# A change to a kernel

A Trainium2 kernel in raw Bass. Each change is traced through the code before it is run; then its result is given, and at the end why.

## The inputs

The reference program's inputs, by name, type and shape:

~~~text
x: float32 [6250, 256]
src: int32 [100000]
dst: int32 [100000]
edge_weight: float32 [100000]
L0_gnn_W0: float32 [256, 256]
L0_gnn_b0: float32 [256]
L0_gnn_g0: float32 [256]
L0_gnn_beta0: float32 [256]
L0_gnn_W1: float32 [256, 256]
L0_gnn_b1: float32 [256]
L0_gnn_g1: float32 [256]
L0_gnn_beta1: float32 [256]
L0_ffn_Wr: float32 [256, 8]
L0_ffn_br: float32 [8]
L0_ffn_ln_g: float32 [8, 256]
L0_ffn_ln_b: float32 [8, 256]
L0_ffn_W1: float32 [8, 256, 1024]
L0_ffn_b1: float32 [8, 1024]
L0_ffn_W2: float32 [8, 1024, 256]
L0_ffn_b2: float32 [8, 256]
L1_gnn_W_self: float32 [256, 256]
L1_gnn_b_self: float32 [256]
L1_gnn_W_msg: float32 [256, 256]
L1_gnn_b_msg: float32 [256]
L1_gnn_ln_gamma: float32 [256]
L1_gnn_ln_beta: float32 [256]
L1_ffn_attention_mask: float32 [8, 1, 1, 512]
L1_ffn_wr: float32 [256, 1]
L1_ffn_br: float32 [1]
L1_ffn_w1: float32 [256, 1024]
L1_ffn_b1: float32 [1024]
L1_ffn_w2: float32 [1024, 256]
L1_ffn_b2: float32 [256]
~~~

## The kernel

This version passes the check below. Parts that the changes do not touch are left out, as marked.

~~~python
from contextlib import ExitStack
import numpy as np
import concourse.bass as bass
from concourse import mybir
ALU = mybir.AluOpType
ACT = mybir.ActivationFunctionType
# ... lines 7 to 12 stand in the diff
N = 6250
D = 256
KB = D // P
H = 1024
HB = H // P
NT = -(-N // P)
LAST = N - (NT - 1) * P
E = 100000
EC = 784
EROWS = E // EC
ETAIL = E - EROWS * EC
EU = 8
GROUPS = 4
SU = GROUPS * EU
NCH = -(-((E + NT * (P - 1)) // P) // SU) * SU
QW = NCH + SU
# ... lines 29 to 37 stand in the diff
MOE_TILES = (TOP * N + EX * (FT - 1)) // FT
KEEP = N // 2 - 1
MOD_TILES = -(-KEEP // FT)
EPS = 1e-5
# ... lines 42 to 47 stand in the diff
        self.eng, self.sem, self.n, self.base = eng, sem, 0, 0
    def done(self, ins):
        ins.then_inc(self.sem, 1)
        self.n += 1
    def settle(self, but=0):
        self.eng.wait_ge(self.sem, self.base + self.n - but)
    def link(self, ins):
        self.done(ins)
        self.settle()
    def enter(self, i, per):
        self.start, self.per, self.base = self.n, per, i * per
    def leave(self, iterations):
        assert self.n - self.start == self.per, (self.n - self.start, self.per)
        self.n, self.base = self.start + iterations * self.per, 0
class PoolWait:
# ... lines 63 to 66 left out
    def __call__(self, sem, value, before):
        self.pool.wait_ge(self.sem, before + 1)
        self.pool.wait_ge(sem, value)
# ... lines 70 to 75 left out
class Program:
    def __init__(self, nc, ctx):
        self.nc, self.ctx, self.names, self.stage = nc, ctx, 0, ""
    def sb(self, name, shape, dt=F32, ctx=None):
        return (ctx or self.ctx).enter_context(self.nc.sbuf_tensor(self.stage + name, shape, dt))
    def ps(self, name, shape, ctx):
        return ctx.enter_context(self.nc.psum_tensor(self.stage + name, shape, F32))
    def sem(self, name, ctx):
        return self.nc.alloc_semaphore(self.stage + name)
def sort_edges_and_normalize(p, io, dram):
    nc = p.nc
    with ExitStack() as ctx:
        key = [p.sb(f"key{k}", [P, EC], I32, ctx) for k in range(2)]
        weight = p.weight1
        win_i = p.sb("win_i", [P, EC], I32, ctx)
        win = p.sb("win", [P, EC], BF16, ctx)
        mask = p.sb("mask", [P, 2, EC], BF16, ctx)
        ones_row = p.sb("ones_row", [P, EC], BF16, ctx)
        pos = p.sb("pos", [P, EC], F32, ctx)
        pos_i = p.sb("pos_i", [P, EC], I32, ctx)
        lane = p.sb("lane", [P, EC], I32, ctx)
        local = p.sb("local_sh", [P, EC], I32, ctx)
        addr = [p.sb("addr0", [P, EC], I32, ctx), p.addr1]
        rec = [p.sb("rec0", [P, EC], I32, ctx), p.rec1]
        count = p.sb("count", [P, NT], F32, ctx)
        room = p.acc[:].rearrange("p t d -> p (t d)")
        fill = room[:, 0:2 * QW].bitcast(I32)
        zero = room[:, 2 * QW:2 * QW + 4 * D]
        wload = room[:, 2 * QW + 4 * D:2 * QW + 4 * D + 4 * KB * D].rearrange("p (k b d) -> p k b d", k=4, b=KB)
        slot_addr = p.sb("slot_addr", [P, SSTEP], I32, ctx)
# ... lines 106 to 114 stand in the diff
        s_const, s_keys0, s_keys1, s_keyfill = s("s_const"), s("s_keys0"), s("s_keys1"), s("s_keyfill")
        s_dve, s_pe, s_addr, s_fill, s_prefill = s("s_dve"), s("s_pe"), s("s_addr"), s("s_fill"), s("s_prefill")
        s_zero, s_xpad, s_x, s_xn, s_xnout = (
            s("s_zero"), s("s_xpad"), s("s_x"), s("s_xn"), s("s_xnout"))
        s_slot = [s(f"s_slot{h}") for h in range(SGROUPS)]
# ... lines 120 to 125 stand in the diff
        def _(pool):
            c = Chain(pool, s_pool)
            c.done(nc.gpsimd.memset(p.ident[:], 0.0))
            c.done(nc.gpsimd.memset(p.before[:], 1.0))
# ... lines 130 to 132 left out
            c.done(nc.gpsimd.iota(p.chunk_no[:], [[1, NCH]], base=0, channel_multiplier=0,
# ... lines 134 to 140 left out
                                    pattern=[[-1, P]], channel_multiplier=1).then_inc(s_const, 1)
            nc.gpsimd.affine_select(out=p.before[:], in_=p.before[:], compare_op=ALU.is_gt, fill=0.0, base=0,
                                    pattern=[[1, P]], channel_multiplier=-1).then_inc(s_const, 1)
            nc.gpsimd.affine_select(out=p.upto[:], in_=p.upto[:], compare_op=ALU.is_ge, fill=0.0, base=0,
# ... lines 145 to 151 stand in the diff
                        pool.indirect_dma_start(
                            dram["table0"], bass.IndirectOffsetOnAxis(ap=slot_addr[:, u:u + 1], axis=0),
# ... lines 154 to 160 stand in the diff
                act.dma_start(wload[:, k, :, :], weights[k].rearrange("(b p) d -> p b d", p=P)).then_inc(s_wload, 16)
            for k in range(4):
                for kb in range(KB):
                    n = k * KB + kb
                    act.wait_ge(s_wT, n + 1)
                    nc.scalar.activation(p.wT[:, k, kb, :], psw[n % 2][:, 0:D], ACT.Copy).then_inc(s_wcopied, 1)
            def fill_slots(h, c0):
# ... lines 168 to 174 stand in the diff
                        fill_slots(h, h * SE)
                with act.Fori(a // SSTEP + (n == 0), b_ // SSTEP) as i:
# ... lines 177 to 182 stand in the diff
            sp.wait_ge(s_keyfill, 2)
            for k, (name, sem) in enumerate((("src", s_keys0), ("dst", s_keys1))):
                sp.dma_start(key[k][0:EROWS, :], io[name][0:EROWS * EC].rearrange("(p c) -> p c", c=EC)).then_inc(sem, 16)
                sp.dma_start(key[k][EROWS:EROWS + 1, 0:ETAIL],
                             io[name][EROWS * EC:E].rearrange("(a c) -> a c", a=1)).then_inc(sem, 16)
            sp.wait_ge(s_keyfill, 3)
            sp.dma_start(weight[0:EROWS, :], io["edge_weight"][0:EROWS * EC].rearrange("(p c) -> p c", c=EC)).then_inc(s_keys1, 16)
            sp.dma_start(weight[EROWS:EROWS + 1, 0:ETAIL],
                         io["edge_weight"][EROWS * EC:E].rearrange("(a c) -> a c", a=1)).then_inc(s_keys1, 16)
            sp.wait_ge(s_fill, 1)
            sp.dma_start(dram["table0"].rearrange("(p q) a -> p (q a)", p=P), fill[:, 0:QW]).then_inc(s_prefill, 16)
# ... lines 194 to 199 left out
            for name in ("moe_in", "moe_out", "mod_in", "mod_out"):
                flat = dram[name].rearrange("(g r) d -> g (r d)", r=4)
                total = flat.shape[0]
                first = 0 if name.endswith("in") else total - P // 4
                for g in range(first, total, P):
# ... lines 205 to 208 left out
            sp.wait_ge(s_xnout, 16 * STEPS)
            small = 0
            with nc.allow_non_contiguous_dma("small parameters"):
                for dst, source in p.small:
                    sp.dma_start(dst, source).then_inc(s_small, 16)
                    small += 1
            sp.wait_ge(s_small, 16 * small)
            sp.wait_ge(s_zero, 1 + 16 * zeros)
        @block.tensor
        def _(pe):
            pe.wait_ge(s_const, 3)
            pe.wait_ge(s_wload, 64)
            for k in range(4):
                for kb in range(KB):
                    n = k * KB + kb
                    if n >= 2:
                        pe.wait_ge(s_wcopied, n - 1)
                    for jb in range(KB):
                        last = nc.tensor.transpose(psw[n % 2][:, jb * P:(jb + 1) * P],
                                                   wload[:, k, jb, kb * P:(kb + 1) * P], p.ident[:])
# ... lines 229 to 237 stand in the diff
            nc.vector.memset(fill, NONE << KEYBITS).then_inc(s_fill, 1)
            nc.vector.memset(xb[:, NT - 1, :], 0.0).then_inc(s_xpad, 1)
            nc.vector.memset(zero, 0.0).then_inc(s_zero, 1)
            c.done(nc.vector.memset(p.ones[:], 1.0))
            c.done(nc.vector.memset(p.eps[:], EPS))
            c.done(nc.vector.memset(ones_row[:], 1.0))
# ... lines 244 to 249 stand in the diff
                c.done(nc.vector.tensor_scalar(local[:], mine[:], P - 1, KEYBITS, ALU.bitwise_and,
                                               ALU.logical_shift_left))
                c.done(nc.vector.memset(pos[:], 0.0))
                c.settle()
                c.done(nc.vector.tensor_copy(win[:], win_i[:]))
                c.link(nc.vector.tensor_tensor(rec[k][:], local[:], other[:], ALU.bitwise_or))
                with dve.Fori(0, STEPS) as i:
                    c.enter(i, U)
                    for u in range(U):
# ... lines 259 to 262 left out
                            c.settle()
                        c.done(nc.vector.tensor_scalar(mask[:, u % 2, :], win[:], p.iota[:, tile], None, ALU.is_equal,
                                                       ALU.add, accum_out=count[:, tile]))
                c.leave(STEPS)
                c.settle()
                nc.vector.tensor_copy(b.count[:], count[:]).then_inc(b.s_count, 1)
                b.starts(dve, c, k, 7, P)
                for first, end in PARTS if k == 0 else ((0, EC),):
                    part = slice(first, end)
                    with dve.Fori(0, STEPS) as i:
                        c.enter(i, 5 * U)
                        def make_mask(u):
                            c.done(nc.vector.tensor_scalar(mask[:, u % 2, part], win[:, part],
                                                           p.iota[:, bass.ds(U * i + u, 1)], None, ALU.is_equal))
                        make_mask(0)
                        for u in range(U):
                            start = b.start[:, bass.ds(U * i + u, 1)]
# ... lines 280 to 285 stand in the diff
                                c.done(nc.vector.tensor_tensor(pos[:, part], pos[:, part], product[:, (u - 1) % 2, part],
                                                               ALU.add))
                            c.settle(but=(u > 0) + (u + 1 < U))
# ... lines 289 to 294 stand in the diff
                    c.leave(STEPS)
                    c.link(nc.vector.tensor_scalar(rank[:, 0, part], win[:, part], float(NT), float(1 << 24), ALU.is_ge,
                                                   ALU.mult))
                    c.link(nc.vector.tensor_tensor(pos[:, part], pos[:, part], rank[:, 0, part], ALU.add))
# ... lines 299 to 308 stand in the diff
                    norm.take(flat(xb[:, bass.ds(U * i + u, 1), :]), U * i + u).then_inc(s_dve, 1)
            c.n += NT
# ... lines 311 to 316 stand in the diff
        tag = f"n{p.names}"
        p.names += 1
        self.stats = p.sb(tag + "stats", [P, NT, 6], F32, ctx)
        self.mean = p.sb(tag + "mean", [P, NT], F32, ctx)
        self.half = p.sb(tag + "half", [P, NT], F32, ctx)
# ... lines 322 to 327 left out
    def finish(self, dve, c):
        v, st = self.p.nc.vector, self.stats
        c.done(v.tensor_tensor(self.mean[:], st[:, :, 1], st[:, :, 4], ALU.add))
        c.done(v.tensor_tensor(self.half[:], st[:, :, 1], st[:, :, 4], ALU.subtract))
        c.done(v.tensor_tensor(self.var[:], st[:, :, 2], st[:, :, 5], ALU.add))
        c.settle()
        c.done(v.tensor_scalar(self.mean[:], self.mean[:], 0.5, None, ALU.mult))
        c.done(v.tensor_tensor(self.half[:], self.half[:], self.half[:], ALU.mult))
        c.done(v.tensor_scalar(self.var[:], self.var[:], 4.0 / D, None, ALU.mult))
        c.settle()
        c.link(v.tensor_tensor(self.var[:], self.var[:], self.half[:], ALU.add))
        v.tensor_scalar(self.var[:], self.var[:], 0.25, None, ALU.mult).then_inc(self.s_var, 1)
        dve.wait_ge(self.s_std, 1)
        c.link(v.reciprocal(self.rstd[:], self.rstd[:]))
    def apply(self, dve, buf, out, sem):
        with dve.Fori(0, STEPS) as i:
            for u in range(U):
                t = bass.ds(U * i + u, 1)
                self.p.nc.vector.tensor_scalar(flat(out[:, t, :]), flat(buf[:, t, 0:D]), self.mean[:, t],
                                               self.rstd[:, t], ALU.subtract, ALU.mult).then_inc(sem, 1)
# ... lines 348 to 352 left out
def send_steps(sp, made, dram, buf, sem):
    with sp.Fori(0, STEPS) as i:
# ... lines 355 to 357 left out
class Binning:
    def __init__(self, p, ctx, bins, chunks):
# ... lines 360 to 370 left out
        self.ps = p.ps(tag + "ps", [P, 512], ctx)
        self.psrow = p.ps(tag + "psrow", [P, 1024], ctx)
        self.s_count = p.sem(tag + "s_count", ctx)
        self.s_sums = p.sem(tag + "s_sums", ctx)
        self.s_whole = p.sem(tag + "s_whole", ctx)
# ... lines 376 to 378 left out
    def products(self, pe, k, count, s_count):
        p, nc, B = self.p, self.p.nc, self.bins
        pe.wait_ge(s_count, k + 1)
        nc.tensor.matmul(self.ps[:, 0:B], p.before[:], self.count[:], start=True, stop=True)
        nc.tensor.matmul(self.ps[:, 64:64 + B], p.ones[:], self.count[:], start=True, stop=True)
        nc.tensor.matmul(self.ps[0:B, 128:129], self.count[:], p.ones[:, 0:1], start=True, stop=True).then_inc(self.s_sums, 1)
        pe.wait_ge(self.s_whole, k + 1)
        nc.tensor.matmul(self.ps[0:B, 192:193], p.upto[0:B, 0:B], self.full[0:B, B:B + 1],
                         start=True, stop=True).then_inc(self.s_cum, 1)
        pe.wait_ge(self.s_ended, k + 1)
        for a in range(0, self.chunks, 512):
            n = min(512, self.chunks - a)
            last = nc.tensor.matmul(self.psrow[0:1, a:a + n], p.ones[0:B, 0:1], self.ended[0:B, a:a + n],
                                    start=True, stop=True)
        last.then_inc(self.s_row, 1)
    def starts(self, dve, c, k, shift, chunk):
# ... lines 395 to 399 left out
        c.done(nc.vector.tensor_copy(self.start[:], self.ps[:, 0:B]))
        c.done(nc.vector.tensor_scalar(self.total[:, 0:B], self.ps[:, 64:64 + B], float(chunk - 1), None, ALU.add))
        c.done(nc.vector.tensor_scalar(self.total[0:B, B:B + 1], self.ps[0:B, 128:129], float(chunk - 1), None, ALU.add))
        c.settle()
        c.link(nc.vector.tensor_copy(self.total_i[:], self.total[:, 0:B + 1]))
        c.link(nc.vector.tensor_single_scalar(self.total_i[:], self.total_i[:], shift, ALU.arith_shift_right))
        c.link(nc.vector.tensor_copy(self.full[:], self.total_i[:]))
        nc.vector.tensor_tensor_scan(self.cum[:], self.onesb[:], self.full[:, 0:B], 0.0,
                                     ALU.mult, ALU.add).then_inc(self.s_whole, 1)
        dve.wait_ge(self.s_whole, k + 1)
        c.link(nc.vector.tensor_tensor(self.cum[:], self.cum[:], self.full[:, 0:B], ALU.subtract))
        c.link(nc.vector.tensor_scalar(self.cum[:], self.cum[:], float(chunk), -1.0, ALU.mult, ALU.add))
        c.link(nc.vector.tensor_tensor(self.start[:], self.start[:], self.cum[:], ALU.add))
    def table(self, dve, c, k, row):
        p, nc, B, M = self.p, self.p.nc, self.bins, self.chunks
        dve.wait_ge(self.s_cum, k + 1)
        c.link(nc.vector.tensor_copy(self.total[0:B, B + 1:B + 2], self.ps[0:B, 192:193]))
        nc.vector.tensor_scalar(self.ended[0:B, :], p.chunk_no[0:B, 0:M], self.total[0:B, B + 1:B + 2], None,
                                ALU.is_ge).then_inc(self.s_ended, 1)
        dve.wait_ge(self.s_row, k + 1)
        c.link(nc.vector.tensor_scalar(row[0:1, 0:M], self.psrow[0:1, 0:M], float(B - 1), None, ALU.min))
def unpack_table(p, table, fields):
    nc = p.nc
    with ExitStack() as ctx:
        raw = p.sb(f"raw{fields}", [P, QW, fields], I32, ctx)
        loc_i = p.sb(f"loc_i{fields}", [P, QW], I32, ctx)
        s_raw, s_dve = p.sem("s_raw", ctx), p.sem("s_dve", ctx)
        block = ctx.enter_context(nc.Block())
        @block.sync
        def _(sp):
            sp.dma_start(raw[:], table.rearrange("(p q) a -> p q a", p=P)).then_inc(s_raw, 16)
        @block.vector
# ... lines 432 to 437 stand in the diff
                c.done(nc.vector.tensor_copy(p.edge_weight[:], raw[:, :, 1].bitcast(F32)))
            c.settle()
            c.link(nc.vector.tensor_copy(p.edge_local[:], loc_i[:]))
def sum_over_edges(p, source, order, weighted):
    nc = p.nc
    with ExitStack() as ctx:
# ... lines 444 to 446 left out
        sums = [p.ps(f"sums{i}", [P, 512], ctx) for i in range(4)]
# ... lines 448 to 452 left out
        STEPE = NCH // SU
        @block.scalar
        def _(act):
            def fill(h, c0):
                nc.scalar.activation(row_slot[:, h * EU:(h + 1) * EU], p.edge_row[:, bass.ds(c0, EU)],
                                     ACT.Copy).then_inc(s_rows[h], 1)
            for h in range(GROUPS):
                fill(h, h * EU)
            with act.Fori(0, STEPE) as i:
# ... lines 462 to 465 left out
        def _(pool):
            pool.wait_ge(s_ready, 2)
            ready = PoolWait(p, pool, s_idle)
            with pool.Fori(0, STEPE) as i:
# ... lines 470 to 476 left out
        def _(pe):
            pe.wait_ge(s_ready, 2)
            with pe.Fori(0, STEPE) as i:
# ... lines 480 to 488 left out
        def _(dve):
# ... lines 490 to 495 left out
            def build(n, c):
                if weighted:
                    ins = nc.vector.tensor_scalar(onehot[:, n % 4, :], p.iota[:], p.edge_local[:, bass.ds(c, 1)],
                                                  p.edge_weight[:, bass.ds(c, 1)], ALU.is_equal, ALU.mult)
                else:
                    ins = nc.vector.tensor_scalar(onehot[:, n % 4, :], p.iota[:], p.edge_local[:, bass.ds(c, 1)],
                                                  None, ALU.is_equal)
# ... lines 503 to 505 left out
            with dve.Fori(0, STEPE) as i:
                for n in range(SU):
                    if n % EU == 0:
                        _, tile_regs = nc.values_load_multi_w_load_instructions(
                            p.tile_of[order][0:1, bass.ds(SU * i + n, EU)], (mybir.EngineType.DVE,), min_val=0,
# ... lines 511 to 517 left out
class Project:
    def __init__(self, p, ctx, rhs, cols, put, take, then):
# ... lines 520 to 523 left out
        self.spare = p.sb("pr_spare", [P, 6], F32, ctx)
        self.ps_flip = [p.ps(f"pr_psflip{i}", [P, 512], ctx) for i in range(4)]
        self.ps_out = [p.ps(f"pr_psout{i}", [P, 512], ctx) for i in range(4)]
        self.s_put, self.s_flip, self.s_copied, self.s_out, self.s_taken = (
            p.sem(f"pr_{x}", ctx) for x in ("s_put", "s_flip", "s_copied", "s_out", "s_taken"))
    def steps(self, eng, tile):
        with eng.Fori(0, STEPS - 1) as i:
# ... lines 531 to 533 left out
        self.i = STEPS - 1
        for u in range(U):
            tile(U * (STEPS - 1) + u, u, U - 1 - u)
    PUT, FLIP = 4, 2
    def dve(self, dve, c):
# ... lines 539 to 543 left out
        for k in range(3):
            p.nc.vector.memset(self.spare[:, k:k + 1], 0.0).then_inc(self.s_taken, 1)
        for t in range(self.PUT):
            put(t, t)
        def tile(t, u, more):
            if u == 0 and follows:
                if isinstance(self.i, int):
                    c.leave(STEPS - 1)
# ... lines 552 to 563 left out
    def pe(self, pe):
        nc, n = self.p.nc, len(self.rhs)
        def flip(t, u):
            pe.wait_ge(self.s_put, n * t + n)
            pe.wait_ge(self.s_copied, t + 1)
            for k in range(n):
                for kb in range(KB):
                    last = nc.tensor.transpose(self.ps_flip[BANK[u]][:, (k * KB + kb) * P:(k * KB + kb + 1) * P],
# ... lines 572 to 575 left out
        def tile(t, u, more):
# ... lines 577 to 580 left out
            for k in range(n):
                for kb in range(KB):
                    last = nc.tensor.matmul(self.ps_out[BANK[u]][:, 0:self.cols],
                                            self.flip[:, u, (k * KB + kb) * P:(k * KB + kb + 1) * P],
                                            self.rhs[k][kb], start=(k + kb == 0), stop=(k == n - 1 and kb == KB - 1))
            last.then_inc(self.s_out, 1)
        self.steps(pe, tile)
    def act(self, act):
        nc, n = self.p.nc, len(self.rhs)
        for k in range(3):
            nc.scalar.activation(self.spare[:, 3 + k:4 + k], self.p.eps[:], ACT.Copy).then_inc(self.s_copied, 1)
        def tile(t, u, more):
            act.wait_ge(self.s_flip, t + 1)
            nc.scalar.activation(self.flip[:, u, :], self.ps_flip[BANK[u]][:, 0:n * D], ACT.Copy).then_inc(self.s_copied, 1)
        self.steps(act, tile)
class SecondScatter:
    def __init__(self, p, ctx, first, end):
        self.p, self.first, self.end = p, first, end
        self.addr = p.sb("sc_addr", [P, SSTEP], I32, ctx)
        self.rec = p.sb("sc_rec", [P, SSTEP, 2], I32, ctx)
        self.s_idle = p.sem("sc_s_idle", ctx)
        self.s_slot = [p.sem(f"sc_s_slot{h}", ctx) for h in range(SGROUPS)]
        self.s_sent = [p.sem(f"sc_s_sent{h}", ctx) for h in range(SGROUPS)]
    def run(self, pool):
        p = self.p
        ready = PoolWait(p, pool, self.s_idle)
        def fill(h, step):
            slots, columns = slice(h * SE, (h + 1) * SE), bass.ds(SSTEP * step + h * SE, SE)
            for out, value in ((self.addr[:, slots], p.addr1[:, columns]),
                               (self.rec[:, slots, 0], p.rec1[:, columns]),
                               (self.rec[:, slots, 1].bitcast(F32), p.weight1[:, columns])):
                p.nc.gpsimd.tensor_copy(out, value).then_inc(self.s_slot[h], 1)
        def send(h):
            for u in range(h * SE, (h + 1) * SE):
                pool.indirect_dma_start(p.table1, bass.IndirectOffsetOnAxis(ap=self.addr[:, u:u + 1], axis=0),
                                        self.rec[:, u, :], None, bounds_check=P * QW - 1,
                                        oob_is_err=False).then_inc(self.s_sent[h], 16)
        for h in range(SGROUPS):
            fill(h, self.first)
            pool.wait_ge(self.s_slot[h], 3)
            send(h)
        with pool.Fori(0, self.end - self.first - 1) as i:
            for h in range(SGROUPS):
                ready(self.s_sent[h], 16 * SE * i + 16 * SE, 2 * (SGROUPS * i + h))
                pool.wait_ge(self.s_idle, 2 * (SGROUPS * i + h) + 2)
                fill(h, self.first + 1 + i)
                ready(self.s_slot[h], 3 * i + 6, 2 * (SGROUPS * i + h) + 1)
                send(h)
        for h in range(SGROUPS):
            pool.wait_ge(self.s_sent[h], 16 * SE * (self.end - self.first))
def gnn_dense(p, wk, biases, gamma, beta, func, residual, copy, scatters):
    nc, v = p.nc, p.nc.vector
    mean_of_edges = len(wk) == 1
    with ExitStack() as ctx:
# ... lines 635 to 637 left out
        def put(t, slots):
            a, x = flat(p.acc[:, bass.ds(t, 1), 0:D]), flat(p.xb[:, bass.ds(t, 1), :])
            if mean_of_edges:
                return [v.scalar_tensor_tensor(out=slots[0], in0=a, scalar=deg[:, bass.ds(t, 1)], in1=x,
                                               op0=ALU.mult, op1=ALU.add)]
# ... lines 643 to 647 left out
        pr = Project(p, ctx, [[p.wT[:, k, kb, :] for kb in range(KB)] for k in wk], D, put, take, then)
# ... lines 649 to 661 left out
        def _(dve):
# ... lines 663 to 672 left out
            def center(t, u):
                v.scalar_tensor_tensor(out=centered[:, u, :], in0=flat(p.acc[:, bass.ds(t, 1), 0:D]),
                                       scalar=norm.mean[:, bass.ds(t, 1)], in1=gamma[:], op0=ALU.subtract,
                                       op1=ALU.mult).then_inc(s_centered, 1)
            def scale(t, u):
                dve.wait_ge(s_centered, t + 1)
                v.scalar_tensor_tensor(out=scaled[:, u, :], in0=centered[:, u, :], scalar=norm.rstd[:, bass.ds(t, 1)],
                                       in1=beta[:], op0=ALU.mult, op1=ALU.add).then_inc(s_scaled, 1)
            center(0, 0)
            center(1, 1)
            scale(0, 0)
            def tile(t, u, more):
                x = flat(p.acc[:, bass.ds(t, 1), 0:D])
                if more >= 1:
                    scale(t + 1, (u + 1) % U)
# ... lines 688 to 693 left out
                if residual is not None:
                    dve.wait_ge(s_summed, t + 1)
                    if u == 0:
                        if isinstance(pr.i, int):
                            c.leave(STEPS - 1)
# ... lines 699 to 710 left out
        def _(act):
            pr.act(act)
            norm.root(act)
            with act.Fori(0, STEPS) as i:
# ... lines 715 to 724 left out
        if residual is None:
            @block.sync
            def _(sp):
                send_steps(sp, s_active, copy, p.xb, s_copy)
                sp.wait_ge(s_copy, 16 * STEPS)
        else:
            @block.sync
            def _(sp):
# ... lines 733 to 735 left out
                with sp.Fori(0, STEPS - 2) as i:
# ... lines 737 to 739 left out
                for u in range(U):
                    t = U * (STEPS - 1) + u
# ... lines 742 to 744 left out
def route_to_experts(p):
    nc, v = p.nc, p.nc.vector
    with ExitStack() as outer:
        logits = p.sb("r_logits", [P, NT, EX], F32, outer)
        with ExitStack() as ctx:
# ... lines 750 to 755 left out
            pr = Project(p, ctx, [[p.Wr[:, kb, :] for kb in range(KB)]], EX, put, take, then)
# ... lines 757 to 770 left out
        with ExitStack() as ctx:
            names = ("expert", "cap", "rest", "hot0", "hot1", "tmp", "place")
            expert, cap, rest, hot0, hot1, tmp, place = (p.sb("r_" + n, [P, NT, EX], F32, ctx) for n in names)
            top = [p.sb(f"r_top{k}", [P, NT], F32, ctx) for k in range(TOP)]
            first = p.sb("r_first", [P, NT], F32, ctx)
# ... lines 776 to 791 left out
            def _(dve):
                c = Chain(dve, s_dve)
                c.link(v.tensor_scalar(expert[:, 0, :], p.iota[:, 0:EX], -float(EX), None, ALU.add))
# ... lines 795 to 797 left out
                c.done(v.tensor_scalar(valid[:], p.node_no[:], float(N), None, ALU.is_lt))
                c.done(v.tensor_scalar(past[:], p.node_no[:], float(N), None, ALU.is_ge))
                c.done(v.tensor_scalar(gap[:, 0:1], p.part_no[:], float(MOE_TILES * FT), None, ALU.add))
                c.settle()
                c.link(v.tensor_scalar(past[:], past[:], gap[:, 0:1], None, ALU.mult))
                values = logits
                for k, hot in enumerate((hot0, hot1)):
                    c.link(v.tensor_reduce(top[k][:], values[:], AX, ALU.max))
                    c.link(v.tensor_tensor(tmp[:], values[:], wide(top[k][:]), ALU.is_equal))
                    c.link(v.tensor_tensor(tmp[:], tmp[:], expert[:], ALU.mult))
                    c.link(v.tensor_reduce(first[:], tmp[:], AX, ALU.min))
                    c.link(v.tensor_tensor(hot[:], expert[:], wide(first[:]), ALU.is_equal))
                    if k == 0:
                        c.link(v.tensor_scalar(cap[:], hot[:], -2.0, 1.0, ALU.mult, ALU.add))
                        c.link(v.tensor_scalar(cap[:], cap[:], 3.0e38, None, ALU.mult))
# ... lines 813 to 815 left out
                for hot in (hot0, hot1):
                    c.done(v.tensor_tensor(hot[:], hot[:], wide(valid[:]), ALU.mult))
# ... lines 818 to 821 left out
                for e in range(EX):
                    c.done(v.tensor_tensor_scan(place[:, :, e], ones[:], tmp[:, :, e], b.start[:, e:e + 1],
                                                ALU.mult, ALU.add))
                c.settle()
                for k, hot in enumerate((hot0, hot1)):
                    c.link(v.tensor_tensor(tmp[:], hot[:], place[:], ALU.mult))
# ... lines 828 to 835 left out
def dispatch(p, into, places, choices, normed):
    nc, v = p.nc, p.nc.vector
    with ExitStack() as ctx:
        row = p.sb("d_row", [P, U, D], F32, ctx)
        slot = p.sb("d_slot", [P, U, TOP], I32, ctx)
# ... lines 841 to 846 left out
        def _(dve):
            def fill(t, u):
                x = flat(p.xb[:, bass.ds(t, 1), :])
                if normed:
                    v.tensor_scalar(row[:, u, :], x, p.norm_in.mean[:, bass.ds(t, 1)],
                                    p.norm_in.rstd[:, bass.ds(t, 1)], ALU.subtract, ALU.mult).then_inc(s_full[u], 1)
                else:
                    v.tensor_copy(row[:, u, :], x).then_inc(s_full[u], 1)
                for k in range(choices):
                    v.tensor_copy(slot[:, u, k:k + 1], p.place_i[:, k, bass.ds(t, 1)]).then_inc(s_full[u], 1)
# ... lines 857 to 863 left out
        def _(pool):
# ... lines 865 to 872 left out
            for u in range(U):
                pool.wait_ge(s_sent[u], 16 * choices * STEPS)
def combine(p, source, choices, add_xb, share, norm, sent, normed, last):
    nc, v = p.nc, p.nc.vector
    with ExitStack() as ctx:
        got = p.sb("c_got", [P, U, TOP, D], F32, ctx)
        slot = p.sb("c_slot", [P, U, TOP], I32, ctx)
# ... lines 880 to 886 left out
        def _(dve):
            c = Chain(dve, s_dve)
            def fill(t, u):
                for k in range(choices):
                    v.tensor_copy(slot[:, u, k:k + 1], p.place_i[:, k, bass.ds(t, 1)]).then_inc(s_slot[u], 1)
# ... lines 892 to 917 left out
        def _(sp):
# ... lines 919 to 923 left out
            sp.wait_ge(s_dve, done_per * STEPS)
            first = U * (STEPS - 1)
            sp.dma_start(tiles(sent, first, NT - 1), p.acc[:, first:NT - 1, 0:D]).then_inc(s_sent, 16)
# ... lines 927 to 933 left out
        def _(pool):
            ready = PoolWait(p, pool, s_idle)
            with pool.Fori(0, STEPS) as i:
                for u in range(U):
                    ready(s_slot[u], choices * i + choices, U * i + u)
                    for k in range(choices):
                        pool.indirect_dma_start(got[:, u, k, :], None, source,
                                                bass.IndirectOffsetOnAxis(ap=slot[:, u, k:k + 1], axis=0)).then_inc(s_got[u], 16)
# ... lines 942 to 945 left out
def ffn(p, source, result, count, weights, experts, func, scatters):
    nc, v = p.nc, p.nc.vector
    W1, W2, b1, b2 = weights
    with ExitStack() as ctx:
        wslots = 2 if experts else 1
        size = wslots * KB * H
        if experts:
            room = p.xb[:].rearrange("p t d -> p (t d)")
        else:
            room = p.sb("f_weights", [P, 2 * size], F32, ctx)
# ... lines 956 to 985 left out
        def _(sp):
            x_dram = source.rearrange("(t p c) d -> t p c d", p=P, c=2)
            y_dram = result[0:count * FT, :].rearrange("(t p c) d -> t p c d", p=P, c=2)
            def at(ap, t):
                return ap[bass.ds(t, 1)].rearrange("a p c d -> (a p) c d")
            def load(t, k):
                sp.dma_start(xin[:, k, :, :], at(x_dram, t)).then_inc(s_x[k], 16)
# ... lines 993 to 1001 left out
            def tile(t, k, uses, first, last, more=True):
# ... lines 1003 to 1006 left out
                sp.dma_start(at(y_dram, t), y[:, k, :, :]).then_inc(s_out[k], 16)
# ... lines 1008 to 1016 left out
        def _(pe):
# ... lines 1018 to 1025 left out
            def tile(t, k, uses, first, last):
# ... lines 1027 to 1029 left out
                for j in range(HB):
                    if not (first and j < 4):
                        pe.wait_ge(s_act, HB * t + j - 3)
                    for kb in range(KB):
                        mm = nc.tensor.matmul(ps_h[j % 4][:, 0:FT], w1[:, wk, kb, j * P:(j + 1) * P], xT[:, kb, :],
                                              start=(kb == 0), stop=(kb == KB - 1))
                    mm.then_inc(s_up, 1)
# ... lines 1037 to 1040 left out
                for j in range(HB):
                    pe.wait_ge(s_act, HB * t + j + 1)
                    for blk in range(2):
                        mm = nc.tensor.matmul(ps_y[blk][:, 0:D], hT[:, k, j, blk * P:(blk + 1) * P], w2[:, wk, j, :],
                                              start=(j == 0), stop=(j == HB - 1))
                mm.then_inc(s_down, 1)
# ... lines 1047 to 1087 left out
def choose_larger_half(p):
    nc, v = p.nc, p.nc.vector
    with ExitStack() as outer:
# ... lines 1091 to 1108 left out
        with ExitStack() as ctx:
            bits, sign, part = (p.sb("h_" + n, [P, NT], I32, ctx) for n in ("bits", "sign", "part"))
# ... lines 1111 to 1120 left out
            at, num, goal, over, start = (cell[:, k:k + 1] for k in range(5))
# ... lines 1122 to 1135 left out
            def _(dve):
# ... lines 1137 to 1152 left out
                def search(r, values, first):
# ... lines 1154 to 1165 left out
                    v.tensor_scalar(hit[:], values, at, None, ALU.is_gt, ALU.add, accum_out=num).then_inc(s_n, 1)
# ... lines 1167 to 1179 left out
                v.tensor_scalar(tie[:], low[:], at, None, ALU.is_equal).then_inc(s_n, 1)
# ... lines 1181 to 1213 left out
        p.ident, p.before, p.upto, p.ones, p.iota = (p.sb(n, [P, P]) for n in ("ident", "before", "upto", "ones", "iota"))
        p.chunk_no, p.part_no, p.node_no = p.sb("chunk_no", [P, NCH]), p.sb("part_no", [P, 1]), p.sb("node_no", [P, NT])
        p.eps, p.idle = p.sb("eps", [P, 1]), p.sb("idle", [1, 2])
        p.acc, p.xb = p.sb("acc", [P, NT, D + 1]), p.sb("xb", [P, NT, D])
        p.edge_row, p.edge_local, p.edge_weight = p.sb("edge_row", [P, QW], I32), p.sb("edge_local", [P, QW]), p.sb("edge_weight", [P, QW])
# ... lines 1219 to 1227 left out
        p.tile_of = [p.sb(f"tile_of{k}", [1, NCH], I32) for k in range(2)]
# ... lines 1229 to 1281 left out
~~~

## The check

Each version is built for the chip and then run in the instruction-level simulator with its race detector on. The run must end, and the outputs must be finite and agree with the reference within bounds. A version can fail by a data race, a semaphore race, a deadlock, NaN or inf, wrong values, a read of memory that it has not written, or a refusal by the build. The simulator fills memory that was never written with NaN and refuses most reads of bytes that still belong to an earlier tile. The race detector takes semaphore waits and drains, with what follows from them, as order. Queue order serves between TensorE's matmuls and transposes, except in the row-tile case below; on another engine it does not order a compute instruction's write after an earlier compute instruction's read, whatever the distance. It also counts as data races, when nothing orders them, two engines on one PSUM bank and 32-partition quadrant, reads included; two matmuls from different row tiles of one tiling mode into one bank and quadrant; and two Pool instructions in which different Q7 cores both read or both write the same 16 partitions, the cores being counted from each operand's start partition. A wait on an engine's compute instruction covers its earlier compute instructions. Most reads of SBUF or PSUM bytes last written under another tensor's name are refused, padding included.

## Change 1, to the kernel above

~~~diff
--- before.py
+++ after.py
@@ -7,6 +7,7 @@
 AX = mybir.AxisListType.X
 F32 = mybir.dt.float32
 BF16 = mybir.dt.bfloat16
+F16 = mybir.dt.float16
 U16 = mybir.dt.uint16
 I32 = mybir.dt.int32
 P = 128
@@ -29,9 +30,12 @@
 SE = 14
 SGROUPS = 4
 SSTEP = SGROUPS * SE
-PARTS = ((0, 112), (112, 336), (336, EC))
+PARTS = ((0, 112), (112, 392), (392, EC))
+SENT = PARTS[-1][0]
 KEYBITS = 13
 NONE = P
+LOWBITS = 9
+LOW = 1 << LOWBITS
 EX = 8
 TOP = 2
 FT = 256
@@ -42,6 +46,8 @@
 ROUNDS, WAYS = 4, 15
 U = 7
 STEPS = NT // U
+PLACED = (EC - SENT) // NT
+assert PLACED * NT == EC - SENT and SENT % SSTEP == 0
 assert STEPS * U == NT and EC % SSTEP == 0 and MOE_TILES % 2 == 0
 class Chain:
     def __init__(self, eng, sem):
@@ -106,9 +112,16 @@
         slot_rec = p.sb("slot_rec", [P, SSTEP], I32, ctx)
         xb = p.xb
         norm = RowNorm(p, ctx)
+        spare = p.sb("spare", [P, PLACED], F32, ctx)
         used = 2 * QW + 4 * D + 4 * KB * D
         product = room[:, used:used + 2 * EC].rearrange("p (b c) -> p b c", b=2)
         rank = room[:, used + 2 * EC:used + 4 * EC].rearrange("p (b c) -> p b c", b=2)
+        used += 4 * EC
+        hot = room[:, used:used + PLACED * (NCH + 2 * P) // 2].bitcast(F16).rearrange("p (b c) -> p b c", b=PLACED)
+        edge_col, edge_lane = (p.edge_weight[:, k * (EC - SENT):(k + 1) * (EC - SENT)] for k in range(2))
+        edge_high, edge_low = (p.edge_row[:, k * (EC - SENT):(k + 1) * (EC - SENT)].bitcast(F32) for k in range(2))
+        numbers = p.edge_local[:, 0:NCH // 2].bitcast(F16)
+        placed = [p.ps(f"placed{k}", [P, 2, 512], ctx) for k in range(2)]
         b = Binning(p, ctx, NT, NCH)
         psw = [p.ps(f"psw{i}", [P, 512], ctx) for i in range(2)]
         s = lambda name: p.sem(name, ctx)
@@ -120,6 +133,7 @@
         s_scat = [s(f"s_scat{h}") for h in range(SGROUPS)]
         s_wload, s_wT, s_wcopied = s("s_wload"), s("s_wT"), s("s_wcopied")
         s_pool, s_idle, s_small = s("s_pool"), s("s_idle"), s("s_small")
+        s_hot, s_placed, s_whole = s("s_hot"), s("s_placed"), s("s_whole")
         block = ctx.enter_context(nc.Block())
         weights = [io["L0_gnn_W0"], io["L0_gnn_W1"], io["L1_gnn_W_self"], io["L1_gnn_W_msg"]]
         @block.gpsimd
@@ -145,7 +159,7 @@
                                     pattern=[[1, P]], channel_multiplier=-1).then_inc(s_const, 1)
             pool.wait_ge(s_prefill, 32)
             ready = PoolWait(p, pool, s_idle)
-            with pool.Fori(0, EC // SSTEP) as i:
+            with pool.Fori(0, SENT // SSTEP) as i:
                 for h in range(SGROUPS):
                     ready(s_slot[h], 2 * i + 2, SGROUPS * i + h)
                     for u in range(h * SE, (h + 1) * SE):
@@ -154,7 +168,7 @@
                             slot_rec[:, u:u + 1], None, bounds_check=P * QW - 1,
                             oob_is_err=False).then_inc(s_scat[h], 16)
             for h in range(SGROUPS):
-                pool.wait_ge(s_scat[h], 16 * EC // SGROUPS)
+                pool.wait_ge(s_scat[h], 16 * SENT // SGROUPS)
         @block.scalar
         def _(act):
             for k in range(4):
@@ -168,7 +182,7 @@
                 slots = slice(h * SE, (h + 1) * SE)
                 nc.scalar.activation(slot_addr[:, slots], addr[0][:, bass.ds(c0, SE)], ACT.Copy).then_inc(s_slot[h], 1)
                 nc.scalar.activation(slot_rec[:, slots], rec[0][:, bass.ds(c0, SE)], ACT.Copy).then_inc(s_slot[h], 1)
-            for n, (a, b_) in enumerate(PARTS):
+            for n, (a, b_) in enumerate(PARTS[:-1]):
                 act.wait_ge(s_addr, n + 1)
                 if n == 0:
                     for h in range(SGROUPS):
@@ -177,6 +191,9 @@
                     for h in range(SGROUPS):
                         act.wait_ge(s_scat[h], 16 * SE * i)
                         fill_slots(h, SSTEP * i + h * SE)
+            act.wait_ge(s_placed, PLACED + EC - SENT + 1)
+            nc.scalar.activation(p.edge_local[:, 0:NCH].rearrange("p (b c) -> p b c", b=2),
+                                 placed[0][:, :, 0:NCH // 2], ACT.Copy, scale=float(LOW)).then_inc(s_whole, 1)
             norm.root(act)
         @block.sync
         def _(sp):
@@ -229,9 +246,34 @@
                     last.then_inc(s_wT, 1)
             for k in range(2):
                 b.products(pe, k, count, b.s_count)
+            def place(slot, start=False, stop=False):
+                for part in range(2):
+                    for half in range(2):
+                        mm = nc.tensor.matmul(placed[part][:, half, 0:NCH // 2],
+                                              hot[:, slot, NCH + part * P:NCH + (part + 1) * P],
+                                              hot[:, slot, half * (NCH // 2):(half + 1) * (NCH // 2)],
+                                              start=start, stop=stop)
+                return mm
+            pe.wait_ge(s_hot, 1)
+            place(0, start=True)
+            with pe.Fori(0, STEPS) as i:
+                for u in range(U):
+                    for j in range(PLACED):
+                        pe.wait_ge(s_hot, 3 * (PLACED * (U * i + u) + j) + 4)
+                        place(j).then_inc(s_placed, 1)
+            pe.wait_ge(s_hot, 3 * (EC - SENT) + 2)
+            place(0, stop=True).then_inc(s_placed, 1)
         @block.vector
         def _(dve):
             c = Chain(dve, s_dve)
+            def spread(n, slot):
+                dve.wait_ge(s_placed, n + 1)
+                at = bass.ds(n, 1)
+                nc.vector.tensor_scalar(hot[:, slot, 0:NCH], numbers, edge_col[:, at], None,
+                                        ALU.is_equal).then_inc(s_hot, 1)
+                for part, value in enumerate((edge_high, edge_low)):
+                    nc.vector.tensor_scalar(hot[:, slot, NCH + part * P:NCH + (part + 1) * P], numbers[:, 0:P],
+                                            edge_lane[:, at], value[:, at], ALU.is_equal, ALU.mult).then_inc(s_hot, 1)
             for k in range(2):
                 nc.vector.memset(key[k][:], (NT + 14) * P).then_inc(s_keyfill, 1)
             nc.vector.memset(weight[:], 0.0).then_inc(s_keyfill, 1)
@@ -244,6 +286,12 @@
             dve.wait_ge(s_keys0, 32)
             dve.wait_ge(s_keys1, 64)
             dve.wait_ge(s_const, 3)
+            c.done(nc.vector.tensor_copy(numbers, p.chunk_no[:]))
+            c.done(nc.vector.memset(p.edge_local[:, NCH:], 0.0))
+            nc.vector.memset(hot, 0.0).then_inc(s_hot, 1)
+            dve.wait_ge(s_hot, 1)
+            for k in range(PLACED):
+                nc.vector.memset(spare[:, k:k + 1], 0.0).then_inc(s_placed, 1)
             for k in range(2):
                 mine, other = key[k], key[1 - k]
                 c.done(nc.vector.tensor_single_scalar(win_i[:], mine[:], 7, ALU.arith_shift_right))
@@ -280,6 +328,9 @@
                             c.settle()
                             c.done(nc.vector.tensor_tensor_scan(rank[:, u % 2, part], ones_row[:, part],
                                                                 mask[:, u % 2, part], start, ALU.mult, ALU.add))
+                            if k == 1:
+                                for j in range(PLACED // 2):
+                                    spread(PLACED * (U * i + u) + j, j)
                             if u + 1 < U:
                                 make_mask(u + 1)
                             if u:
@@ -289,6 +340,9 @@
                             c.done(nc.vector.tensor_scalar(start, rank[:, u % 2, end - 1:end], 0.0, None, ALU.add))
                             c.done(nc.vector.tensor_tensor(product[:, u % 2, part], rank[:, u % 2, part],
                                                            mask[:, u % 2, part], ALU.mult))
+                            if k == 1:
+                                for j in range(PLACED // 2, PLACED):
+                                    spread(PLACED * (U * i + u) + j, j)
                         c.settle()
                         c.link(nc.vector.tensor_tensor(pos[:, part], pos[:, part], product[:, (U - 1) % 2, part],
                                                        ALU.add))
@@ -299,10 +353,23 @@
                     c.link(nc.vector.tensor_copy(pos_i[:, part], pos[:, part]))
                     c.done(nc.vector.tensor_single_scalar(lane[:, part], pos_i[:, part], P - 1, ALU.bitwise_and))
                     c.link(nc.vector.tensor_single_scalar(win_i[:, part], pos_i[:, part], 7, ALU.arith_shift_right))
-                    nc.vector.scalar_tensor_tensor(out=addr[k][:, part], in0=lane[:, part], scalar=float(QW),
-                                                   in1=win_i[:, part], op0=ALU.mult, op1=ALU.add).then_inc(s_addr, 1)
+                    if k == 0 and first == SENT:
+                        c.done(nc.vector.tensor_copy(edge_lane, lane[:, part]))
+                        c.done(nc.vector.tensor_copy(edge_col, win_i[:, part]))
+                        c.link(nc.vector.tensor_single_scalar(pos_i[:, part], rec[0][:, part], LOWBITS,
+                                                              ALU.arith_shift_right))
+                        c.done(nc.vector.tensor_single_scalar(lane[:, part], rec[0][:, part], LOW - 1, ALU.bitwise_and))
+                        c.link(nc.vector.tensor_scalar(edge_high, pos_i[:, part], -float(NONE << (KEYBITS - LOWBITS)),
+                                                       None, ALU.add))
+                        nc.vector.tensor_copy(edge_low, lane[:, part]).then_inc(s_addr, 1)
+                    else:
+                        nc.vector.scalar_tensor_tensor(out=addr[k][:, part], in0=lane[:, part], scalar=float(QW),
+                                                       in1=win_i[:, part], op0=ALU.mult,
+                                                       op1=ALU.add).then_inc(s_addr, 1)
                     dve.wait_ge(s_addr, len(PARTS) + 1 if k else PARTS.index((first, end)) + 1)
                 b.table(dve, c, k, p.tile_of[k])
+            dve.wait_ge(s_placed, PLACED + EC - SENT)
+            nc.vector.memset(hot[:, 0, :], 0.0).then_inc(s_hot, 1)
             dve.wait_ge(s_x, 32)
             with dve.Fori(0, STEPS) as i:
                 for u in range(U):
@@ -311,6 +378,9 @@
             c.settle()
             norm.finish(dve, c)
             norm.apply(dve, xb, xb, s_xn)
+            dve.wait_ge(s_whole, 1)
+            whole = p.edge_local[:, 0:NCH].rearrange("p (b c) -> p b c", b=2)
+            nc.vector.tensor_tensor(whole, whole, placed[1][:, :, 0:NCH // 2], ALU.add).then_inc(s_whole, 1)
 class RowNorm:
     def __init__(self, p, ctx):
         self.p = p
@@ -432,6 +502,9 @@
         def _(dve):
             c = Chain(dve, s_dve)
             dve.wait_ge(s_raw, 16)
+            if fields == 1:
+                c.link(nc.vector.tensor_tensor(p.edge_local[:], p.edge_local[:], raw[:, :, 0], ALU.add))
+                c.link(nc.vector.tensor_copy(raw[:, :, 0], p.edge_local[:]))
             c.done(nc.vector.tensor_single_scalar(p.edge_row[:], raw[:, :, 0], (1 << KEYBITS) - 1, ALU.bitwise_and))
             c.done(nc.vector.tensor_single_scalar(loc_i[:], raw[:, :, 0], KEYBITS, ALU.arith_shift_right))
             if fields == 2:
~~~

### Trace

1. Hunks in diff order.
- Constants: F16; PARTS becomes (0,112), (112,392), (392,784); SENT, LOWBITS, LOW, PLACED and an assert are added.
- Buffers: `spare`, `hot`, views of `edge_weight`, `edge_row` and `edge_local`, and PSUM `placed` (two of [P, 2, 512]).
- Semaphores: s_hot, s_placed, s_whole.
- Pool: scatter loop and closing wait cut to SENT.
- ACT: the last part leaves the slot loop; a copy of `placed[0]` into `edge_local` is added.
- PE: `place` matmuls after `b.products`.
- DVE: `spread`, set-up memsets, spreads inside the k == 1 loop, another tail for the third part, a final memset and a final add.
- `unpack_table`: two added instructions for fields == 1.

2. Constants. N = 6250 gives NT = 49, and 7 * 7 = 49. E + 49*127 = 106223; divided by 128 this is 829; rounded up to a multiple of SU = 32, NCH = 832 and QW = 864. SENT = 392, and PLACED = 392 // 49 = 8, with 8*49 = 392. SSTEP = 56 and 392 = 7*56, so the assert holds. PARTS edges 112 and 392 are 2 and 7 steps, which suits the ACT loop bounds.

3. Does the carved space in `room` fit? `p.acc` is [P, 49, 257], 12593 floats. `used` starts at 1728 + 1024 + 2048 = 4800; product ends at 6368, rank at 7936. `hot` takes 8 * (832 + 256) / 2 = 4352 floats and ends at 12288. It fits with 305 floats over. `edge_weight` and `edge_row` views end at 784 of 864. `numbers` takes 416 of the 864 floats of `edge_local`. `spare` is 32 bytes. SBUF growth is trivial.

4. Does the new PSUM fit? `p.ps` always makes F32 tensors and enters them in the context given. All of these take the same `ctx`, and remain live while the block is built:
- `placed = [p.ps(f"placed{k}", [P, 2, 512], ctx) for k in range(2)]`: 2*512*4 = 4096 bytes each, 8192 together, 4 banks.
- `self.ps = p.ps(tag + "ps", [P, 512], ctx)`: 2048 bytes, 1 bank.
- `self.psrow = p.ps(tag + "psrow", [P, 1024], ctx)`: 4096 bytes, 2 banks.
- `psw = [p.ps(f"psw{i}", [P, 512], ctx) for i in range(2)]`: 4096 bytes, 2 banks.
The sum is 8192 + 2048 + 4096 + 4096 = 18432 bytes per partition. The Trainium skill's page "PSUM — Partial Sum Buffer" gives 16 KiB per partition, 8 banks of 2 KiB, that is 16384 bytes. Nine banks are asked for. Before the change the same list was 10240 bytes, five banks.

5. Could some of those share or be freed early? `b = Binning(p, ctx, NT, NCH)` passes the function's ctx, and its printed lines use it directly. `psw` is read by ACT and written by PE inside the block, so it lives too. No line closes a tensor between `placed` and `psw`. Allocation in order reaches 8192, 10240, 14336, 16384, and then `psw1` asks for 2048 more with nothing left. That is a failure while the kernel is being built, before any instruction runs.

6. Scatter counts. The pool waits `2 * i + 2` on s_slot for i = 0..6. ACT fills from parts 0 and 1, seven steps in all, each filling every group twice. Closing wait 16 * 392 // 4 = 1568 = 16 * 14 * 7, which matches 98 sends per group. This closes.

7. s_hot arithmetic. The memset of `hot` gives 1; each spread adds 3, so spread n ends at 3n + 4, which is what PE waits for with n = 8*(7i + u) + j: first trip 4, middle n = 196 gives 592, last n = 391 gives 1177. The final memset makes 1178 = 3*392 + 2, matching PE's last wait. s_placed begins at 8 from `spare`; spread n reuses slot n % 8 and waits n + 1, which needs place n - 8 done. The counts agree.

8. Does PE reach `place` in time? PE first runs `for k in range(2): b.products(pe, k, ...)`. For k = 1 that includes `pe.wait_ge(self.s_ended, k + 1)`, that is 2. The second s_ended increment comes from `b.table(dve, c, 1, ...)`, which DVE issues after the whole k = 1 rank loop. Inside that loop, the first u issues spreads 0..3 (waits 1..4) and then 4..7 (waits 5..8), all met by the eight memsets. At u = 1, spread 8 waits for s_placed 9. The ninth increment can only come from `place(j).then_inc(s_placed, 1)`, which stands behind PE's wait on s_ended 2. DVE waits for PE and PE for DVE: a certain deadlock, were the program to be built. The k = 0 round has no spreads, so it does not hang there.

9. Operand legality. `place` has F16 lhsT [128, 128] and F16 rhs [128, 416], output 416 fp32 columns in one bank each (the second index of `placed` steps 512 fp32, 2 KiB). `start=True` on each of the four banks once, then accumulation: each group has its own bank, so no clear hits another. One-hot values: columns up to 831 and lanes up to 127 are exact in F16. `edge_high` is the record shifted by 9 minus 128 << 4 = 2048, so it runs from -2048 to at most -1, exact in F16; `edge_low` is below 512. These values are sound.

10. The sum after unpacking. `edge_local` gets 512 * high + low, and the prefill NONE << 13 in table0 is added back with `raw`; 128 << 13 = 1048576 = 2048 * 512, so a placed slot gives the record and an empty one keeps its prefill. A scattered slot has zero in `edge_local`. All are below 2^24, hence exact in fp32. Columns 832 to 863 are zeroed by the memset. The add in place follows `s_whole` 1 from ACT, and ACT waits for 8 + 392 + 1 = 401 increments, so `placed` is complete. This is correct in value.

11. Weighing. Two faults stand. The deadlock of step 8 is certain at run time, but the PSUM total of step 4 stops the construction itself: nine banks against eight, with every term printed. That comes first on any schedule, so the forecast is that the build will refuse the kernel for lack of PSUM space at the last `psw` tensor.

Verdict before the run: the build refuses it (chance of passing: 2 in 100).

### Result

The version was refused by the build.

~~~text
AssertionError: ran out of PSUM while allocating tensor sort_psw1 (dt.float32[128, 512])
  line 1320, in build: stage("sort", sort_edges_and_normalize, io, dram)
  line 1319, in stage: make(p, *args)
  line 126, in sort_edges_and_normalize: psw = [p.ps(f"psw{i}", [P, 512], ctx) for i in range(2)]
  line 88, in ps: return ctx.enter_context(self.nc.psum_tensor(self.stage + name, shape, F32))
~~~

## Trying a fix

Step 4 found this fault: `sort_psw1` is the ninth 2 KiB bank of `[128, 512]` float32, after 16384 bytes are taken. The two `psw` buffers can live in `placed`, once PE waits for their last copies. Step 8's deadlock is mended too, by splitting `products`.

~~~diff
--- before.py
+++ after.py
@@ -124,5 +124,5 @@
         placed = [p.ps(f"placed{k}", [P, 2, 512], ctx) for k in range(2)]
         b = Binning(p, ctx, NT, NCH)
-        psw = [p.ps(f"psw{i}", [P, 512], ctx) for i in range(2)]
+        psw = [placed[i][:, 0, :] for i in range(2)]
         s = lambda name: p.sem(name, ctx)
         s_const, s_keys0, s_keys1, s_keyfill = s("s_const"), s("s_keys0"), s("s_keys1"), s("s_keyfill")
@@ -245,6 +245,5 @@
                                                    wload[:, k, jb, kb * P:(kb + 1) * P], p.ident[:])
                     last.then_inc(s_wT, 1)
-            for k in range(2):
-                b.products(pe, k, count, b.s_count)
+            pe.wait_ge(s_wcopied, 4 * KB)
             def place(slot, start=False, stop=False):
                 for part in range(2):
@@ -257,4 +256,6 @@
             pe.wait_ge(s_hot, 1)
             place(0, start=True)
+            b.products(pe, 0, count, b.s_count)
+            b.open_products(pe, 1, b.s_count)
             with pe.Fori(0, STEPS) as i:
                 for u in range(U):
@@ -262,4 +263,5 @@
                         pe.wait_ge(s_hot, 3 * (PLACED * (U * i + u) + j) + 4)
                         place(j).then_inc(s_placed, 1)
+            b.close_products(pe, 1)
             pe.wait_ge(s_hot, 3 * (EC - SENT) + 2)
             place(0, stop=True).then_inc(s_placed, 1)
@@ -382,4 +384,5 @@
             whole = p.edge_local[:, 0:NCH].rearrange("p (b c) -> p b c", b=2)
             nc.vector.tensor_tensor(whole, whole, placed[1][:, :, 0:NCH // 2], ALU.add).then_inc(s_whole, 1)
+            dve.wait_ge(s_whole, 2)
 class RowNorm:
     def __init__(self, p, ctx):
@@ -448,4 +451,7 @@
         self.s_row = p.sem(tag + "s_row", ctx)
     def products(self, pe, k, count, s_count):
+        self.open_products(pe, k, s_count)
+        self.close_products(pe, k)
+    def open_products(self, pe, k, s_count):
         p, nc, B = self.p, self.p.nc, self.bins
         pe.wait_ge(s_count, k + 1)
@@ -456,4 +462,6 @@
         nc.tensor.matmul(self.ps[0:B, 192:193], p.upto[0:B, 0:B], self.full[0:B, B:B + 1],
                          start=True, stop=True).then_inc(self.s_cum, 1)
+    def close_products(self, pe, k):
+        p, nc, B = self.p, self.p.nc, self.bins
         pe.wait_ge(self.s_ended, k + 1)
         for a in range(0, self.chunks, 512):
~~~

Seven banks remain. Eight copies finish before `place` reuses them. The 392 placements now precede the wait for `s_ended` 2, so DVE can reach `table`. The starting `place` precedes the `s_sums` increments, likely awaited in `starts`, before slot 0 is overwritten. The last DVE sum is awaited before the next stage. The main risks are views of `placed` and orderings in left-out lines; the counts agree, so a pass is likelier than not. Chance of passing: 77 in 100.

The patched version passed the check.

The run confirms that seven banks fit and that the patched order ends without a race; the patched version was not run on a chip. The patch cures the fault. It gives up the separate `psw` banks, and PE must await all eight weight copies before the first `products`. That `starts` waits for `s_sums` was a guess at left-out lines. The split of `products` and the added wait for `s_whole` 2 were not tested alone.

## Why change 1 failed

The deciding rule is PSUM's size, from the Trainium skill's page "PSUM — Partial Sum Buffer": 8 banks of 2 KiB per partition. Tensors entered in one context are all live together, so a helper class that takes the same `ctx` counts too. Before the change the function asked for five banks, which left room for `psw` to have its own. Buffers used at different times may share a bank's bytes, but only with a wait or a drain, or what follows from them, between the last reader of the old contents and the first writer of the new.

On a chip. The build refuses this version, so no program exists and nothing reaches a chip.

The trace in hindsight. Steps 4 and 5 decided it, and their space reckoning holds. Step 7 is incomplete: the matmuls of `place(0, start=True)` increment nothing, and `spread(0, 0)` waits only for a `spare` memset. In the failing version nothing orders the start's read of slot 0 before that spread's write, so step 10's "This is correct in value" does not follow there. The patched version issues the start before both rounds of `products`, and the run reported no race. Step 8's wait cycle was never run, since the build stopped first; the patched version puts the 392 placements ahead of the wait for `s_ended` 2, and its run ended. The values of steps 9 and 10 are borne out by the patched version's outputs, within the check's bounds.

To carry over. When a change adds PSUM tensors to a function, add up every PSUM tensor that is live at the same time, those held by outer contexts or made inside helper classes included, against eight 2 KiB banks.
